# A change to a kernel

A Trainium2 kernel in raw Bass. Each change is traced through the code before it is run; then its result is given, and at the end why.

## The inputs

The reference program's inputs, by name, type and shape:

~~~text
x: float32 [16, 64, 256]
ctx_1024: float32 [16, 1601, 256]
L0_xattn_Wq: float32 [256, 1024]
L0_xattn_Wkv: float32 [256, 2048]
L0_xattn_Wo: float32 [1024, 256]
L0_xattn_ln_g: float32 [256]
L0_xattn_ln_b: float32 [256]
L0_attn_q_heads: float32 [256, 256]
L0_attn_k_heads: float32 [256, 256]
L0_attn_v_heads: float32 [256, 256]
L0_attn_output_proj: float32 [256, 256]
L0_ffn_Wgate: float32 [256, 8]
L0_ffn_bgate: float32 [8]
L0_ffn_W1: float32 [8, 256, 512]
L0_ffn_b1: float32 [8, 512]
L0_ffn_W2: float32 [8, 256, 512]
L0_ffn_b2: float32 [8, 512]
L0_ffn_Wg: float32 [8, 512, 512]
L0_ffn_bg: float32 [8, 512]
L0_ffn_Wl: float32 [8, 512, 512]
L0_ffn_bl: float32 [8, 512]
L0_ffn_W3: float32 [8, 512, 256]
L0_ffn_b3: float32 [8, 256]
~~~

## The kernel

This version passes the check below. Parts that the changes do not touch are left out, as marked.

~~~python
from contextlib import ExitStack
import concourse.bass as bass
from concourse import mybir
F32 = mybir.dt.float32
F32R = mybir.dt.float32r
U32 = mybir.dt.uint32
I32 = mybir.dt.int32
ALU = mybir.AluOpType
ACT = mybir.ActivationFunctionType
AX_X = mybir.AxisListType.X
P = 128
B, NQ, DIM = 16, 64, 256
NK = 1601
HEADS, DH = 16, 64
TOK = B * NQ
TT = TOK // P
DC = DIM // P
PAIRS = HEADS // 2
HALF = TOK // 2
UH = HEADS // 2
UQ = UH * NQ
UNITS = 2 * B
KT = -(-NK // P)
LAST = NK - (KT - 1) * P
# ... lines 25 to 31 stand in the diff
    if isinstance(value, int) and value <= 0:
        return
    eng.wait_ge(sem, value)
def rows(t):
    return LAST if t == KT - 1 else P
class LayerNorm:
    def __init__(self, nc, sb, ps, sem, tag, x, ident, halfpow, split, xn=None):
        self.nc, self.x, self.ident, self.halfpow, self.split = nc, x, ident, halfpow, split
        self.st = sb(f"{tag}_st", [P, TT, 6], F32)
        self.mv = sb(f"{tag}_mv", [P, TT, 2], F32)
        self.ve = sb(f"{tag}_ve", [P, TT], F32)
        self.rstd = sb(f"{tag}_rstd", [P, TT], F32)
        self.xn = sb(f"{tag}_xn", [P, TT, DIM], F32) if xn is None else xn
        if not split:
            self.hT = sb(f"{tag}_hT", [P, DC, TOK], F32)
        if split:
            self.hTh = sb(f"{tag}_hTh", [P, DC, TOK], F32R)
            self.hTl = sb(f"{tag}_hTl", [P, DC, TOK], F32R)
        self.ps = ps
        self.stats = sem(f"{tag}_stats")
        self.aggr = sem(f"{tag}_aggr")
        self.veps = sem(f"{tag}_veps")
        self.root = sem(f"{tag}_root")
        self.norm = sem(f"{tag}_norm")
        self.turned = sem(f"{tag}_turned")
        self.copied = sem(f"{tag}_copied")
        self.high = sem(f"{tag}_high")
        self.low = sem(f"{tag}_low")
# ... lines 60 to 100 left out
    def vector_low(self, v):
        for th in range(2):
            for c in range(DC):
                cols = slice(th * HALF, (th + 1) * HALF)
# ... lines 105 to 111 left out
def constants(nc, ident, ones, halfpow, res_x, x, zeroed, made, x_in):
    with nc.Block() as block:
        @block.gpsimd
        def _(pool):
# ... lines 116 to 119 left out
            pool.affine_select(out=ident[:, :], in_=ident[:, :], compare_op=ALU.not_equal, fill=1.0, base=0,
                               pattern=[[-1, P]], channel_multiplier=1).then_inc(made, 1)
# ... lines 122 to 128 left out
    def sem(name):
        kept.append(ctx.enter_context(nc.semaphore(name)))
        return kept[-1]
# ... lines 132 to 135 left out
class Context:
    def __init__(self, sb):
        self.raw = sb("raw", [P, KT, DIM], F32)
        self.nrm = sb("nrm", [P, KT, DIM], F32)
        self.st = sb("st", [P, KT, 6], F32)
        self.msum, self.mdif, self.vsum = (sb(n, [P, KT], F32) for n in ("msum", "mdif", "vsum"))
        self.ve, self.negmu = sb("ve", [P, KT], F32), sb("negmu", [P, KT], F32)
        self.rstd, self.shift = sb("rstd", [P, KT], F32), sb("shift", [P, KT], F32)
    def load(self, sp, ctx_in, n, t, arrived):
        sp.dma_start(self.raw[0:rows(t), t, :], ctx_in[n, t * P:t * P + rows(t), :]).then_inc(arrived, 16)
# ... lines 146 to 153 left out
    def vector_moments(self, v, c_mom, c_ve, before):
# ... lines 155 to 160 left out
        v.tensor_tensor(mdif[:, :], mdif[:, :], mdif[:, :], ALU.mult).then_inc(c_mom, 1)
        v.tensor_scalar(vsum[:, :], vsum[:, :], 1.0 / DIM, EPS, ALU.mult, ALU.add).then_inc(c_mom, 1)
        v.wait_ge(c_mom, 5 * before + 5)
        v.scalar_tensor_tensor(out=self.ve[:, :], in0=mdif[:, :], scalar=0.25, in1=vsum[:, :],
                               op0=ALU.mult, op1=ALU.add).then_inc(c_ve, 1)
    def pool_root(self, pool, halfpow, c_rstd, c_shift, before):
        pool.tensor_tensor(self.rstd[:, :], self.ve[:, :], halfpow[:, 0:KT], ALU.pow).then_inc(c_rstd, 1)
        pool.wait_ge(c_rstd, before + 1)
        pool.tensor_tensor(self.shift[:, :], self.negmu[:, :], self.rstd[:, :], ALU.mult).then_inc(c_shift, 1)
class Queries:
    def __init__(self, sb, sem):
        self.raw = sb("qr", [P, DC, UQ], F32)
        self.high = sb("qsh", [P, 2, DC, UQ], F32R)
        self.low = sb("qsl", [P, 2, DC, UQ], F32R)
        self.arrived, self.high_made, self.low_made = sem("q_in"), sem("qs_high"), sem("qs_low")
        self.stored = [sem(f"stored{n}") for n in range(STAGES)]
    def load(self, sp, QT, r, u):
        for c in range(DC):
            src = QT[u * PAIRS // 2:(u + 1) * PAIRS // 2, :, c, bass.ds(r, 1), :]
            sp.dma_start(self.raw[:, c, :].rearrange("p (k n) -> p k n", n=2 * NQ),
                         src.rearrange("k p a n -> p k (a n)")).then_inc(self.arrived, 16)
    def split_high(self, v, u, loads):
        v.wait_ge(self.arrived, 16 * DC * loads)
        v.tensor_copy(self.high[:, u], self.raw[:, :, :]).then_inc(self.high_made, 1)
    def split_low(self, v, u, loads):
# ... lines 186 to 191 stand in the diff
        sb = lambda n, s, d: ctx.enter_context(nc.sbuf_tensor(n, s, d))
        sem = collecting(nc, ctx, spent)
        bank = ctx.enter_context(nc.psum_tensor("q_banks", [P, 8, HALF], F32))
        ln = LayerNorm(nc, sb, bank[:, 0:4, :], sem, "ln1", res_x, ident, halfpow, True)
        wq = sb("wq", [P, DC, HEADS * DH], F32)
        wqh = sb("wqh", [P, DC, HEADS * DH], F32R)
        wql = sb("wql", [P, DC, HEADS * DH], F32R)
        wk = sb("wk", [P, PAIRS, DIM], F32)
        gain_row = sb("gain_row", [P, DIM], F32)
        wk_sum, wk_less = sb("wk_sum", [P, PAIRS], F32), sb("wk_less", [P, PAIRS], F32)
# ... lines 202 to 206 left out
        wq_in, wk_in = [sem(f"wq_in{j}") for j in range(CUTS)], [sem(f"wk_in{j}") for j in range(2)]
        wq_high, wq_low = sem("wq_high"), sem("wq_low")
        row_in, wk_scaled, wk_summed, wk_meaned = sem("row_in"), sem("wk_scaled"), sem("wk_summed"), sem("wk_meaned")
# ... lines 210 to 225 left out
        with nc.Block() as block:
# ... lines 227 to 341 left out
            def _(v):
# ... lines 343 to 361 left out
                def low_queries(p):
                    for th in range(2):
                        cols = slice(th * HALF, (th + 1) * HALF)
# ... lines 365 to 409 left out
SLOTS = 2 * KT
LAG = KT + 8
# ... lines 412 to 414 left out
class Step:
    def __init__(self, r, c):
        self.r, self.c = r, c
# ... lines 418 to 424 left out
    def unit(self, start):
        c = self.c - start
        if c % KT:
            return None
        r = self.r + c // SLOTS
        if isinstance(r, int) and not 0 <= r < B:
            return None
        return r, c % SLOTS // KT
# ... lines 433 to 454 left out
def clock(eng, step):
    for c in range(-2 * SLOTS, 2 * SLOTS):
        step(Step(0, c))
    with eng.Fori(2, B - 2) as r:
        for c in range(SLOTS):
            step(Step(r, c))
    for c in range(4 * SLOTS):
        step(Step(B - 2, c))
def spread(start):
    return lambda t: start + 5 * t // 3
def value_weights(cx):
    return cx.raw[:, 0:DC * HEADS * DH // DIM, :].rearrange("p a b -> p (a b)").rearrange(
        "p (c h d) -> p c h d", c=DC, h=HEADS)
def output_weights(cx):
# ... lines 469 to 475 stand in the diff
        sem = collecting(nc, ctx, spent)
        raw, nrm, st, ve, negmu, rstd, shift = cx.raw, cx.nrm, cx.st, cx.ve, cx.negmu, cx.rstd, cx.shift
        ch = sb("ch", [P, KT, DIM], F32R)
        cl = sb("cl", [P, KT, DIM], F32R)
        th = sb("th", [P, KT, DC, P], F32R)
        tl = sb("tl", [P, KT, DC, P], F32R)
        qh, ql = first.high, first.low
        s = sb("s", [P, 2, KT, UQ], F32)
        ph = sb("ph", [P, RING, UQ], F32R)
        pl = sb("pl", [P, RING, UQ], F32R)
        top = sb("top", [P, UQ], F32)
        top_col_s = sb("top_col_s", [P, 4], F32)
        turned, rnow = cx.turned, sb("rnow", [P, KT], F32)
        o = sb("o", [P, 2, DC, UQ], F32)
        score = ps("score", [P, 2, UQ])
        acc = ps("acc", [P, 2, DC, UQ])
        misc = ps("misc", [P, 2, 4, P])
# ... lines 493 to 499 stand in the diff
        q_low, stored = first.low_made, first.stored
        scored, copied, maxed = sem("scored"), sem("copied"), sem("maxed")
        top_turned, top_col, top_spread = sem("top_turned"), sem("top_col"), sem("top_spread")
        shifted, expd, p_high, p_low = sem("shifted"), sem("expd"), sem("p_high"), sem("p_low")
        counting = sem("counting")
        multiplied, drained = sem("multiplied"), sem("drained")
        slot = lambda r, u, t: SLOTS * r + KT * u + t
        unit = lambda r, u: 2 * r + u
        tile = lambda n, t: KT * n + t
        at_norm, at_high, at_low = spread(-12), spread(-11), spread(-10)
        at_turned = lambda g: at_high(TG * g) - 6
        at_raw = lambda t: spread(-11)(t) - SLOTS
        at_stats = lambda t: t - 27
        at_root = -14
        at_rows, at_rows_low = spread(LAG - KT + 1), spread(LAG - KT + 2)
        def begins(r):
# ... lines 516 to 521 stand in the diff
            @block.sync
            def _(sp):
                def step(k):
                    for n, t in later(k.context(at_raw)):
                        wait(sp, c_norm, tile(n - 2, t) + 1)
                        cx.load(sp, ctx_in, n, t, raw_in[t])
                    for n, g in later(k.groups(at_turned)):
                        wait(sp, t_low, tile(n - 1, min(TG * (g + 1), KT)))
                        cx.load_turned(sp, turned_in, turned_last, n, g, turned_arrived[g])
                    if fetched(f := k.unit(-9)):
                        r, u = f
                        if begins(r) and u == 1:
                            for i, landed in enumerate(stored):
                                sp.wait_ge(landed, 64 * len(range(i, PAIRS, STAGES)))
                        sp.wait_ge(q_low, unit(r, u))
                        first.load(sp, QT, r, u)
                    if (f := k.unit(KT + LAG + 1)):
                        r, u = f
                        sp.wait_ge(drained, unit(r, u) + 1)
                        for c in range(DC):
# ... lines 542 to 558 stand in the diff
                pool.memset(cl[:, :, 0:1].bitcast(F32), 0.0).then_inc(counting, 1)
                clear(pool, earlier)
                def step(k):
                    for n, _ in later([(n, 0) for n in k.batch(at_root)]):
                        pool.wait_ge(c_ve, 2 * n)
# ... lines 564 to 569 stand in the diff
                pe.wait_ge(counting, 2)
                def step(k):
                    if (f := k.back(0)):
                        r, u, t = f
                        if t == 0:
                            pe.wait_ge(q_low, unit(r, u) + 1)
                        if u == 0:
                            pe.wait_ge(t_low, tile(r, t) + 1)
                        wait(pe, copied, slot(r, u, t) - 1)
# ... lines 579 to 582 left out
                        m.then_inc(scored, 1)
                    if (f := k.back(LAG)):
                        r, u, t = f
                        if t == 0:
                            wait(pe, drained, unit(r, u) - 1)
                        if u == 0:
                            pe.wait_ge(r_low, tile(r, t) + 1)
                        pe.wait_ge(p_low, slot(r, u, t) + 1)
# ... lines 591 to 596 left out
                    if (f := k.unit(KT + 1)):
                        r, u = f
                        pe.wait_ge(maxed, (KT - 1) * (unit(r, u) + 1))
                        wait(pe, shifted, KT * (unit(r, u) - 1))
                        for q in range(4):
                            m = pe.transpose(misc[:, u, q, :], top[:, q * P:(q + 1) * P], ident[:, :])
                        m.then_inc(top_turned, 1)
                    if (f := k.unit(KT + 3)):
                        r, u = f
                        pe.wait_ge(top_col, unit(r, u) + 1)
# ... lines 607 to 612 stand in the diff
                def step(k):
                    for n in k.batch(0):
                        if not isinstance(n, int) or n > 0:
                            act.wait_ge(c_shift, n)
                        wait(act, copied, SLOTS * n)
                        act.activation(rnow[:, :], rstd[:, :], ACT.Copy).then_inc(rated, 1)
                    if (f := k.back(LAG - 2)):
                        r, u, t = f
                        n = rows(t)
                        act.wait_ge(expd, slot(r, u, t) + 1)
                        wait(act, multiplied, slot(r, u, t) - (RING - 2))
                        act.activation(ph[0:n, ring(t), :], s[0:n, u, t, :], ACT.Copy).then_inc(p_high, 1)
# ... lines 625 to 629 left out
                    for n, t in later(k.context(at_norm)):
                        act.wait_ge(c_shift, n)
                        wait(act, r_low, tile(n - 1, t) + 1)
                        m = rows(t)
                        act.activation(nrm[0:m, t, :], raw[0:m, t, :], ACT.Identity, bias=shift[0:m, t:t + 1],
                                       scale=rstd[0:m, t:t + 1]).then_inc(c_norm, 1)
                    if (f := k.back(0)):
                        r, u, t = f
                        n = rows(t)
                        act.wait_ge(scored, slot(r, u, t) + 1)
                        if begins(r) and u == 1 and t == 0:
                            for i, landed in enumerate(stored):
                                act.wait_ge(landed, 64 * len(range(i, PAIRS, STAGES)))
                        wait(act, p_low, slot(r - 1, u, t) + 1)
                        if u == 0 and t == 0:
                            act.wait_ge(rated, r + 1)
                        act.activation(s[0:n, u, t, :], score[0:n, slot(0, u, t) % 2, :], ACT.Copy,
                                       scale=rnow[0:n, t:t + 1]).then_inc(copied, 1)
                    for n, t in k.context(at_high):
                        g = t // TG
                        if isinstance(n, int) and n == 0:
                            act.wait_ge(turned0[g], 16)
                        else:
                            act.wait_ge(turned_arrived[g], 16 * n)
                        wait(act, scored, slot(n - 1, 1, t) + 1)
                        m = rows(t)
                        act.activation(th[:, t, :, 0:m], turned[:, t, :, 0:m], ACT.Copy).then_inc(t_high, 1)
                    if (f := k.unit(KT + LAG)):
                        r, u = f
# ... lines 659 to 664 stand in the diff
                def step(k):
                    if (f := k.unit(KT + 2)):
                        r, u = f
                        v.wait_ge(top_turned, unit(r, u) + 1)
                        wait(v, top_spread, unit(r, u))
                        v.tensor_reduce(top_col_s[:, :], misc[:, u], AX_X, ALU.max).then_inc(top_col, 1)
                    if (f := k.back(LAG - 4)):
                        r, u, t = f
                        n = rows(t)
                        if t == 0:
                            v.wait_ge(top_spread, unit(r, u) + 1)
                        v.tensor_tensor(s[0:n, u, t, :], s[0:n, u, t, :], misc[0:n, u], ALU.subtract
                                        ).then_inc(shifted, 1)
                    if (f := k.back(LAG - 1)):
# ... lines 679 to 681 left out
                        v.tensor_tensor(pl[0:n, ring(t), :], s[0:n, u, t, :], ph[0:n, ring(t), :].bitcast(F32),
                                        ALU.subtract).then_inc(p_low, 1)
                    if (f := k.back(1)):
                        r, u, t = f
                        n = rows(t)
                        if t == 1:
                            wait(v, top_turned, unit(r, u))
                            v.wait_ge(copied, slot(r, u, t) + 1)
# ... lines 690 to 694 left out
                    if fetched(f := k.unit(-5)):
                        r, u = f
                        wait(v, scored, KT * (unit(r, u) - 1))
# ... lines 698 to 709 left out
                    for n, t in k.context(at_low):
                        m = rows(t)
                        v.wait_ge(t_high, tile(n, t) + 1)
                        v.tensor_tensor(tl[:, t, :, 0:m], turned[:, t, :, 0:m], th[:, t, :, 0:m].bitcast(F32),
                                        ALU.subtract).then_inc(t_low, 1)
                    for n, t in k.context(at_rows_low):
                        m = rows(t)
                        v.wait_ge(r_high, tile(n, t) + 1)
                        v.tensor_tensor(cl[0:m, t, 1:DIM], nrm[0:m, t, 1:DIM], ch[0:m, t, 1:DIM].bitcast(F32),
                                        ALU.subtract).then_inc(r_low, 1)
                    for n, t in k.context(at_rows):
                        m = rows(t)
# ... lines 722 to 807 stand in the diff
                        j = 2 * p + t
                        pe.wait_ge(at_in[j % ATS], 16 * (j // ATS + 1))
                        for c in range(DC):
                            for hh in range(2):
                                m = pe.matmul(pv[hh * DH:(hh + 1) * DH, t, :],
                                              wf[:, c, (2 * p + hh) * DH:(2 * p + hh + 1) * DH],
# ... lines 814 to 827 stand in the diff
                    if p + 1 < PAIRS:
                        values(p + 1)
                    if p == 0:
                        pe.wait_ge(wo_low, 1)
                    for i in range(TT):
                        if i % (TT // 2) == 0:
                            pe.wait_ge(v_low, 2 * p + i // (TT // 2) + 1)
                        w = slice(i * P, (i + 1) * P)
                        m = three_passes(pe, po[:, i, :], vh[:, p % 2, w], vl[:, p % 2, w], woh[:, p, :], wol[:, p, :],
                                         p == 0 and i % 2 == 0, p == PAIRS - 1, skip_group_check=True)
                        if p == PAIRS - 1:
                            m.then_inc(out_made, 1)
                        elif i == TT - 1:
# ... lines 841 to 852 stand in the diff
                        wait(act, v_scaled, 2 * p + t)
                        act.activation(iv[:, :], pi[:, t, :], ACT.Copy).then_inc(i_copied, 1)
                        act.wait_ge(v_scaled, 2 * p + t + 1)
                        if p >= 2:
# ... lines 857 to 876 stand in the diff
                        v.wait_ge(i_copied, 2 * p + t + 1)
                        v.wait_ge(v_made, 2 * p + t + 1)
                        wait(v, v_low, 2 * p + t)
                        v.tensor_tensor(vu[:, :], pv[:, t, :], iv[:, :], ALU.mult).then_inc(v_scaled, 1)
# ... lines 881 to 891 stand in the diff
def self_attention(nc, res_x, ident, halfpow, Wqkv, WoT, XG):
    with ExitStack() as ctx:
        sb = lambda n, s, d: ctx.enter_context(nc.sbuf_tensor(n, s, d))
        sem = lambda n: ctx.enter_context(nc.semaphore(n))
        bank = ctx.enter_context(nc.psum_tensor("s_banks", [P, 8, HALF], F32))
        ln = LayerNorm(nc, sb, bank[:, 0:4, :], sem, "ln2", res_x, ident, halfpow, False)
        w = sb("w_qkv", [P, 3, DC, DIM], F32)
        wo = sb("w_so", [P, DC, DIM], F32)
        qT = sb("s_qT", [P, DC, TOK], F32)
        vb = sb("s_vb", [P, B, SPAIRS, 2 * SD], F32)
# ... lines 902 to 912 left out
        w_in, wo_in, nil_set, cleared = sem("s_w_in"), sem("s_wo_in"), sem("s_nil_set"), sem("s_cleared")
        g1, g2, g3, cast, v_zero = sem("s_g1"), sem("s_g2"), sem("s_g3"), sem("s_cast"), sem("s_v_zero")
        q_made, q_copied, k_made, k_laid = sem("s_q_made"), sem("s_q_copied"), sem("s_k_made"), sem("s_k_laid")
        k_laid0, v_made, v_laid = sem("s_k_laid0"), sem("s_v_made"), sem("s_v_laid")
        scored, topped, shifted, expd, summed, inverted, normed = (
            sem("s_scored"), sem("s_topped"), sem("s_shifted"), sem("s_expd"), sem("s_summed"), sem("s_inverted"),
            sem("s_normed"))
        turned, a_copied, o_made, o_copied, y_made, added = (sem("s_turned"), sem("s_a_copied"), sem("s_o_made"),
# ... lines 921 to 923 left out
        with nc.Block() as block:
            @block.sync
            def _(sp):
# ... lines 927 to 930 left out
                flat = XG.rearrange("(p n m) d -> p n (m d)", p=P, n=pieces)
# ... lines 932 to 936 left out
            def _(pool):
# ... lines 938 to 941 left out
                pool.affine_select(out=mine8[:, :], in_=mine8[:, :], compare_op=ALU.is_ge, fill=0.0, base=0,
                                   pattern=[[-SD, 8]], channel_multiplier=1).then_inc(g2, 1)
                pool.affine_select(out=above[:, :], in_=above[:, :], compare_op=ALU.is_ge, fill=-1e30, base=0,
                                   pattern=[[-1, NQ]], channel_multiplier=1).then_inc(g2, 1)
                pool.affine_select(out=above2[:, :], in_=above2[:, :], compare_op=ALU.is_ge, fill=-1e30, base=-NQ,
                                   pattern=[[-1, NQ]], channel_multiplier=1).then_inc(g2, 1)
                pool.wait_ge(g2, 3)
                pool.affine_select(out=mine8[:, :], in_=mine8[:, :], compare_op=ALU.is_ge, fill=0.0, base=SD - 1,
                                   pattern=[[SD, 8]], channel_multiplier=-1).then_inc(g2, 1)
# ... lines 951 to 1127 left out
            def _(v):
# ... lines 1129 to 1148 left out
                def invert(i):
                    v.wait_ge(expd, i + 1)
                    if i >= 2:
                        v.wait_ge(inverted, i - 1)
                        v.wait_ge(normed, i - 1)
                    v.tensor_reduce(tot[:, i % 2], s[:, i % 4], AX_X, ALU.add).then_inc(summed, 1)
                    v.wait_ge(summed, i + 1)
                    v.reciprocal(inv[:, i % 2], tot[:, i % 2]).then_inc(inverted, 1)
# ... lines 1157 to 1172 left out
E, F = 8, 512
FC = F // P
TOP = 2
# ... lines 1176 to 1178 left out
BIASES = 4 * FC
def route(nc, res_x, ident, ones, halfpow, Wgate, bgate, xn, share, comb, place, placef, spots, owner, earlier):
    with ExitStack() as ctx:
        sb = lambda n, s, d: ctx.enter_context(nc.sbuf_tensor(n, s, d))
        ps = lambda n, s: ctx.enter_context(nc.psum_tensor(n, s, F32))
        sem = lambda n: ctx.enter_context(nc.semaphore(n))
# ... lines 1185 to 1189 left out
        before = sb("r_before", [P, P], F32)
# ... lines 1191 to 1194 left out
        which = sb("r_which", [P, TT, 8], U32)
# ... lines 1196 to 1205 left out
        ends = sb("r_ends", [P, 4, E], F32)
        base = sb("r_base", [P, E], F32)
# ... lines 1208 to 1222 left out
        at, n = {}, 0
# ... lines 1224 to 1351 left out
def experts(nc, res_x, ident, W1, W2, Wg, Wl, W3, Bias, b3, XG, YG, xn, share, comb, place, placef, spots, owner, out):
    with ExitStack() as ctx:
        sb = lambda n, s, d: ctx.enter_context(nc.sbuf_tensor(n, s, d))
        ps = lambda n, s: ctx.enter_context(nc.psum_tensor(n, s, F32))
        sem = lambda n: ctx.enter_context(nc.semaphore(n))
# ... lines 1357 to 1362 left out
        bias = sb("e_bias", [P, 2, BIASES], F32)
# ... lines 1364 to 1382 left out
        py = ps("py", [P, MT // P, DIM])
# ... lines 1384 to 1386 left out
        x_in, bx_in, bg_in = ([sem(f"e_{n}{b}") for b in range(2)] for n in ("x_in", "bx_in", "bg_in"))
# ... lines 1388 to 1390 left out
        turned, x_high, x_low = sem("e_turned"), sem("e_x_high"), sem("e_x_low")
# ... lines 1392 to 1417 left out
        with nc.Block() as block:
# ... lines 1419 to 1482 left out
            def _(pe):
                def first(i, b, h):
# ... lines 1485 to 1546 left out
            def _(act):
                def first(i):
# ... lines 1549 to 1575 left out
                def step(i, b, h):
# ... lines 1577 to 1580 left out
                    if on(i + 1):
                        for f in range(FC):
# ... lines 1583 to 1586 left out
                            act.activation(x1[:, f % 2, :], pp[:, f, 0, :], ACT.Identity,
                                           bias=bias[:, 1 - b, f:f + 1]).then_inc(x1_done, 1)
# ... lines 1589 to 1601 left out
                    if on(i):
                        for f in range(FC):
# ... lines 1604 to 1607 left out
                            act.activation(tanh[:, f % 2, :], pp[:, f, 0, :], ACT.Tanh, scale=0.5,
                                           bias=halfg[:, b, f:f + 1]).then_inc(tanh_done, 1)
                            act.activation(g[:, f % 2, :], pp[:, f, 0, :], ACT.Identity,
                                           bias=bias[:, b, 2 * FC + f:2 * FC + f + 1]).then_inc(g_done, 1)
# ... lines 1612 to 1621 left out
            def _(v):
                def first(i):
# ... lines 1624 to 1700 left out
    with ExitStack() as ctx:
        sem = lambda n: ctx.enter_context(nc.semaphore(n))
        got = ctx.enter_context(nc.sbuf_tensor("f_got", [P, TT, TOP, DIM], F32))
        half = ctx.enter_context(nc.sbuf_tensor("f_half", [P, TOP, TT], F32))
# ... lines 1705 to 1712 left out
        with nc.Block() as block:
# ... lines 1714 to 1752 left out
            def _(sp):
                sp.dma_start(b3s[:, :], b3).then_inc(b3_in, 16)
                to = out.rearrange("b q d -> (b q) d").rearrange("(i p) d -> p i d", p=P)
                for i in range(TT):
                    sp.wait_ge(mixed, TOP * (i + 1))
                    sp.dma_start(to[:, i, :], res_x[:, i, :]).then_inc(stored, 16)
                sp.wait_ge(stored, 16 * TT)
def layer(nc, x, ctx_in, turned_in, turned_last, g_row, Wq, WkT, Wv, Wo, ln_g, ln_b, Wqkv, WoT, Wgate, bgate, W1, W2, Wg, Wl, W3, Bias, b3, out):
    scratch = lambda n, s: nc.dram_tensor(n, s, F32, kind="Internal").ap()
    QT = scratch("queries_scratch", (PAIRS, P, DC, B, 2 * NQ))
    OT = scratch("outputs_scratch", (PAIRS, P, DC, B, 2 * NQ))
    IV = scratch("inverse_scratch", (PAIRS, B, 2 * NQ))
    XG = scratch("routed_scratch", (ROWS, DIM))
    YG = scratch("expert_scratch", (ROWS, DIM))
    with ExitStack() as ctx:
        sb = lambda n, s, d: ctx.enter_context(nc.sbuf_tensor(n, s, d))
        sem = lambda n: ctx.enter_context(nc.semaphore(n))
        ident, ones, halfpow = sb("ident", [P, P], F32), sb("ones", [P, P], F32), sb("halfpow", [P, 16], F32)
        res_x = sb("res_x", [P, TT, DIM], F32)
# ... lines 1772 to 1774 left out
        x_in = [sem(f"x_in{j}") for j in range(TT // 2)]
        constants(nc, ident, ones, halfpow, res_x, x, sem("zeroed"), sem("made"), x_in)
        spent, spent2, spent3 = [], [], []
        with ExitStack() as rows_ctx:
            cx = Context(lambda n, s, d: rows_ctx.enter_context(nc.sbuf_tensor(n, s, d)))
            gain = rows_ctx.enter_context(nc.sbuf_tensor("gain", [P, DC], F32))
# ... lines 1781 to 1792 stand in the diff
        xn = sb("xn", [P, TT, DIM], F32)
        route(nc, res_x, ident, ones, halfpow, Wgate, bgate, xn, share, comb, place, placef, spots, owner, spent3)
        experts(nc, res_x, ident, W1, W2, Wg, Wl, W3, Bias, b3, XG, YG, xn, share, comb, place, placef, spots, owner, out)
def kernel(x, ctx_1024, L0_xattn_Wq, L0_xattn_Wkv, L0_xattn_Wo, L0_xattn_ln_g, L0_xattn_ln_b, L0_attn_q_heads,
           L0_attn_k_heads, L0_attn_v_heads, L0_attn_output_proj, L0_ffn_Wgate, L0_ffn_bgate, L0_ffn_W1, L0_ffn_b1,
# ... lines 1798 to 1803 left out
    turned = ctx_1024.transpose(0, 2, 1).reshape(B, DC, P, NK)
# ... lines 1805 to 1828 left out
~~~

## The check

Each version is built for the chip and then run in the instruction-level simulator with its race detector on. The run must end, and the outputs must be finite and agree with the reference within bounds. A version can fail by a data race, a semaphore race, a deadlock, NaN or inf, wrong values, a read of memory that it has not written, or a refusal by the build. The simulator fills memory that was never written with NaN and refuses most reads of bytes that still belong to an earlier tile.

## Change 1, to the kernel above

~~~diff
--- before.py
+++ after.py
@@ -25,7 +25,8 @@
 TG = 4
 GROUPS = -(-KT // TG)
 EPS = 1e-5
-STAGES, CUTS = 3, 4
+STAGES, CUTS, ATS = 3, 4, 4
+HELD = 2 * KT * DIM + HEADS * DH + 2 * P + 16 + 2 * TOK + HALF + ATS * DC * HALF * 2
 ROWS_BEHIND = {(5, 1): (0, 3), (6, 0): (3, 6), (6, 1): (6, 9), (7, 0): (9, 11), (7, 1): (11, KT)}
 SCALE = DH ** -0.5
 def wait(eng, sem, value):
@@ -186,6 +187,47 @@
         v.wait_ge(self.high_made, loads)
         v.tensor_tensor(self.low[:, u], self.raw[:, :, :], self.high[:, u].bitcast(F32), ALU.subtract
                         ).then_inc(self.low_made, 1)
+class Outputs:
+    def __init__(self, sb, sem):
+        sb("held_rows", [P, 2 * KT * DIM], F32)
+        self.first_row = sb("first_row", [P, HEADS * DH], F32)
+        self.sums, self.inverse = sb("sums", [P, P], F32), sb("parts_of_one", [P, P], F32)
+        self.gain0 = sb("gain0", [P, 16], F32)
+        self.rows = sb("ir", [PAIRS, 2, TOK], F32)
+        self.whose = sb("whose_r", [PAIRS, PAIRS // 2, P], F32R)
+        self.at = sb("at", [P, ATS, DC, B // 2, P], F32)
+        self.weights_in, self.wo_in, self.row_in, self.folded = sem("weights_in"), sem("wo_in"), sem("row_in"), sem("folded")
+        self.ones_made, self.first_cut, self.both_cut = sem("ones_made"), sem("first_cut"), sem("both_cut")
+        self.whose_made, self.row_scaled = sem("whose_made"), sem("row_scaled")
+        self.bias_made, self.bias_set = sem("bias_made"), sem("bias_set")
+        self.sums_in, self.inverted = sem("sums_in"), sem("inverted")
+        self.parts_out, self.parts_in = sem("parts_out"), sem("parts_in")
+        self.at_in = [sem(f"at_in{a}") for a in range(ATS)]
+        self.landed = [sem("o_out0"), sem("o_out1")]
+    def load(self, sp, OT, j):
+        p, t = j // 2, j % 2
+        sp.dma_start(self.at[:, j % ATS], OT[p, :, :, t * B // 2:(t + 1) * B // 2, :]).then_inc(self.at_in[j % ATS], 16)
+    def load_sums(self, sp, OT, half):
+        for p in range(half * PAIRS // 2, (half + 1) * PAIRS // 2):
+            sp.dma_start(self.sums[p * B:(p + 1) * B, :], OT[p, 0, 0]).then_inc(self.sums_in, 16)
+    def invert(self, v, half):
+        w = slice(half * P // 2, (half + 1) * P // 2)
+        v.wait_ge(self.sums_in, 16 * PAIRS // 2 * (half + 1))
+        v.reciprocal(self.inverse[w, :], self.sums[w, :]).then_inc(self.inverted, 1)
+    def store_inverse(self, sp, IV, half):
+        w = slice(half * PAIRS // 2, (half + 1) * PAIRS // 2)
+        sp.wait_ge(self.inverted, half + 1)
+        sp.dma_start(IV[w].rearrange("k b n -> (k b) n"), self.inverse[half * P // 2:(half + 1) * P // 2, :]
+                     ).then_inc(self.parts_out, 16)
+    def load_rows(self, sp, IV, half):
+        sp.wait_ge(self.parts_out, 16 * (half + 1))
+        sp.wait_ge(self.whose_made, 1)
+        for p in range(PAIRS // 2):
+            for hh in range(2):
+                r = 2 * p + hh
+                sp.dma_start(self.rows[r:r + 1, half, :].rearrange("k (b t) -> k b t", t=NQ),
+                             IV[half * PAIRS // 2 + p:half * PAIRS // 2 + p + 1, :, hh * NQ:(hh + 1) * NQ]
+                             ).then_inc(self.parts_in, 16)
 def queries(nc, res_x, x_in, ident, halfpow, Wq, WkT, QT, ctx_in, turned_in, turned_last, cx, gain, bias, ln_g, ln_b,
             g_row, gb_in, turned0, first, spent):
     with ExitStack() as ctx:
@@ -469,7 +511,8 @@
     return cx.nrm[:, 0:PAIRS, :]
 def inverse_rows(cx):
     return cx.nrm[:, PAIRS:PAIRS + 2, :].rearrange("p a b -> p (a b)")
-def attend(nc, ident, halfpow, ctx_in, turned_in, turned_last, cx, QT, OT, Wv, Wo, weights_in, turned0, first, earlier, spent):
+def attend(nc, ident, halfpow, ctx_in, turned_in, turned_last, cx, QT, OT, IV, Wv, Wo, g_row, gain, bias, turned0, first, outs,
+           earlier, spent):
     with ExitStack() as ctx:
         sb = lambda n, s, d: ctx.enter_context(nc.sbuf_tensor(n, s, d))
         ps = lambda n, s: ctx.enter_context(nc.psum_tensor(n, s, F32))
@@ -493,7 +536,7 @@
         raw_in = [sem(f"raw_in{t}") for t in range(KT)]
         turned_arrived = [sem(f"turned_in{g}") for g in range(GROUPS)]
         rated = sem("rated")
-        o_out = [sem("o_out0"), sem("o_out1")]
+        o_out, weights_in = outs.landed, outs.weights_in
         c_stats, c_mom, c_ve, c_rstd, c_shift = sem("c_stats"), sem("c_mom"), sem("c_ve"), sem("c_rstd"), sem("c_shift")
         c_norm = sem("c_norm")
         t_high, t_low, r_high, r_low = sem("t_high"), sem("t_low"), sem("r_high"), sem("r_low")
@@ -516,6 +559,8 @@
             return isinstance(r, int) and r == 0
         def fetched(f):
             return f and not (begins(f[0]) and f[1] == 0)
+        def ends(f, u):
+            return f and isinstance(f[0], int) and f == (B - 1, u)
         def later(found):
             return [f for f in found if not (isinstance(f[0], int) and f[0] == 0)]
         with nc.Block() as block:
@@ -542,17 +587,30 @@
                             dst = OT[u * PAIRS // 2:(u + 1) * PAIRS // 2, :, c, bass.ds(r, 1), :]
                             sp.dma_start(dst.rearrange("k p a n -> p k (a n)"),
                                          o[:, u, c, :].rearrange("p (k n) -> p k n", n=2 * NQ)).then_inc(o_out[u], 16)
-                        if isinstance(r, int) and r == B - 1 and u == 0:
-                            sp.wait_ge(c_norm, KT * (B - 1))
-                            sp.dma_start(value_weights(cx), Wv.rearrange("(c p) (h d) -> p c h d", p=P, d=DH)
-                                         ).then_inc(weights_in, 16)
-                            sp.wait_ge(r_low, KT * B)
-                            sp.dma_start(output_weights(cx), Wo.rearrange("(j p) d -> p j d", p=P)
-                                         ).then_inc(weights_in, 16)
+                    if ends(k.unit(KT + 1), 0):
+                        sp.wait_ge(c_norm, KT * (B - 1))
+                        sp.dma_start(value_weights(cx), Wv.rearrange("(c p) (h d) -> p c h d", p=P, d=DH)
+                                     ).then_inc(weights_in, 16)
+                    if ends(k.unit(KT + 2), 1):
+                        sp.wait_ge(scored, KT * UNITS)
+                        sp.dma_start(outs.first_row[:, :], Wv[0:1, :].broadcast_to([P, HEADS * DH])).then_inc(outs.row_in, 16)
+                        sp.dma_start(outs.gain0[:, 0:1], g_row.rearrange("(a d) -> a d", a=1)[:, 0:1].broadcast_to([P, 1])
+                                     ).then_inc(outs.row_in, 16)
+                        sp.wait_ge(r_low, KT * B)
+                        sp.dma_start(output_weights(cx), Wo.rearrange("(j p) d -> p j d", p=P)
+                                     ).then_inc(outs.wo_in, 16)
+                    if ends(k.unit(KT + LAG + 2), 0):
+                        sp.wait_ge(o_out[0], 16 * DC * B)
+                        sp.wait_ge(p_low, SLOTS * B - KT)
+                        outs.load_sums(sp, OT, 0)
+                        for j in range(ATS):
+                            outs.load(sp, OT, j)
+                    if ends(k.unit(KT + LAG - 2), 1):
+                        outs.store_inverse(sp, IV, 0)
+                        outs.load_rows(sp, IV, 0)
                 clock(sp, step)
-                for u in range(2):
-                    sp.wait_ge(o_out[u], 16 * DC * B)
-                sp.wait_ge(weights_in, 32)
+                sp.wait_ge(outs.wo_in, 16)
+                sp.wait_ge(outs.parts_in, 16 * PAIRS)
             @block.gpsimd
             def _(pool):
                 pool.memset(ch[:, :, 0:1].bitcast(F32), 1.0).then_inc(counting, 1)
@@ -564,6 +622,33 @@
                         wait(pool, c_norm, KT * (n - 1))
                         pool.wait_ge(rated, n)
                         cx.pool_root(pool, halfpow, c_rstd, c_shift, n - 1)
+                    if ends(k.unit(KT + 2), 1):
+                        fold()
+                def fold():
+                    picks = outs.rows[:, 0, 0:HALF]
+                    pool.wait_ge(scored, KT * UNITS)
+                    pool.memset(picks, 1.0).then_inc(outs.ones_made, 1)
+                    pool.wait_ge(outs.ones_made, 1)
+                    pool.affine_select(out=picks, in_=picks, compare_op=ALU.is_ge, fill=0.0, base=0,
+                                       pattern=[[1, HALF]], channel_multiplier=-DH).then_inc(outs.first_cut, 1)
+                    pool.wait_ge(outs.first_cut, 1)
+                    pool.affine_select(out=picks, in_=picks, compare_op=ALU.is_ge, fill=0.0, base=DH - 1,
+                                       pattern=[[-1, HALF]], channel_multiplier=DH).then_inc(outs.both_cut, 1)
+                    pool.wait_ge(outs.both_cut, 1)
+                    pool.tensor_copy(outs.whose[:, :, :], picks.rearrange("r (k j) -> r k j", k=PAIRS // 2)
+                                     ).then_inc(outs.whose_made, 1)
+                    flat = value_weights(cx).rearrange("p c h d -> p c (h d)")
+                    pool.wait_ge(outs.row_in, 32)
+                    pool.tensor_scalar(outs.first_row[:, :], outs.first_row[:, :], outs.gain0[:, 0:1], None, ALU.mult
+                                       ).then_inc(outs.row_scaled, 1)
+                    pool.wait_ge(outs.bias_made, 2)
+                    for c in range(DC):
+                        pool.tensor_scalar(flat[:, c, :], flat[:, c, :], gain[:, c:c + 1], None, ALU.mult
+                                           ).then_inc(outs.row_scaled, 1)
+                    for c in range(DC):
+                        pool.wait_ge(outs.row_scaled, c + 2)
+                        pool.tensor_tensor(flat[:, c, :], flat[:, c, :], outs.first_row[:, :], ALU.subtract
+                                           ).then_inc(outs.folded, 1)
                 clock(pool, step)
             @block.tensor
             def _(pe):
@@ -607,6 +692,15 @@
                         for q in range(4):
                             m = pe.transpose(misc[:, u, q, :], top_col_s[:, q:q + 1].broadcast_to([P, P]), ident[:, :])
                         m.then_inc(top_spread, 1)
+                    if ends(k.unit(KT + 3), 1):
+                        flat = value_weights(cx).rearrange("p c h d -> p c (h d)")
+                        pe.wait_ge(weights_in, 16)
+                        pe.wait_ge(copied, SLOTS * B)
+                        for n in range(2):
+                            for c in range(DC):
+                                m = pe.matmul(score[0:1, n, :], bias[:, c:c + 1], flat[:, c, n * UQ:(n + 1) * UQ],
+                                              start=c == 0, stop=c == DC - 1)
+                            m.then_inc(outs.bias_made, 1)
                 clock(pe, step)
             @block.scalar
             def _(act):
@@ -659,6 +753,10 @@
                         act.wait_ge(multiplied, KT * (unit(r, u) + 1))
                         wait(act, o_out[u], 16 * DC * r)
                         act.activation(o[:, u], acc[:, u], ACT.Copy).then_inc(drained, 1)
+                    if ends(k.unit(KT + LAG - 3), 1):
+                        act.wait_ge(outs.folded, DC)
+                        act.wait_ge(outs.bias_made, 2)
+                        act.activation(value_weights(cx).rearrange("p c h d -> p c (h d)")[0:1, 0, :], score[0:1, :, :], ACT.Copy).then_inc(outs.bias_set, 1)
                 clock(act, step)
             @block.vector
             def _(v):
@@ -722,86 +820,50 @@
                         wait(v, c_norm, tile(n - 1, t) + 1)
                         wait(v, multiplied, slot(n - 1, 1, t) + 1)
                         v.tensor_copy(ch[0:m, t, 1:DIM], nrm[0:m, t, 1:DIM]).then_inc(r_high, 1)
+                    if ends(k.unit(KT + LAG - 4), 1):
+                        outs.invert(v, 0)
                 clock(v, step)
-def project_out(nc, res_x, cx, gain, bias, ones, OT, IV, earlier, spent):
+def project_out(nc, res_x, cx, OT, IV, outs, earlier, spent):
     with ExitStack() as ctx:
         sb = lambda n, s, d: ctx.enter_context(nc.sbuf_tensor(n, s, d))
         ps = lambda n, s: ctx.enter_context(nc.psum_tensor(n, s, F32))
         sem = collecting(nc, ctx, spent)
-        wv, wo = value_weights(cx), output_weights(cx)
-        wf = sb("wf", [P, DC, HEADS * DH], F32)
+        wo, at, at_in = output_weights(cx), outs.at, outs.at_in
+        wf = value_weights(cx).rearrange("p c h d -> p c (h d)")
+        sb("held", [P, HELD], F32)
         woh = sb("woh", [P, PAIRS, DIM], F32R)
         wol = sb("wol", [P, PAIRS, DIM], F32R)
-        at = sb("at", [P, ATS, DC, B // 2, 2 * NQ], F32)
         vh = sb("vh", [P, 2, TOK], F32R)
         vl = sb("vl", [P, 2, TOK], F32R)
-        whose_r = sb("whose_r", [HEADS, PAIRS, 2 * DH], F32R)
-        sums, parts_of_one = sb("sums", [P, 2 * NQ], F32), sb("parts_of_one", [P, 2 * NQ], F32)
-        ir, irh, irl = sb("ir", [HEADS, TOK], F32), sb("irh", [HEADS, TOK], F32R), sb("irl", [HEADS, TOK], F32R)
+        irh, irl = sb("irh", [PAIRS, 2, TOK], F32R), sb("irl", [PAIRS, 2, TOK], F32R)
         vu, iv = sb("vu", [P, HALF], F32), inverse_rows(cx)
         pv = ps("pv", [P, 2, HALF])
         pi = ps("pi", [P, 2, HALF])
         po = ps("po", [P, TT, DIM])
-        ones_made, first_cut, both_cut, whose_made = sem("ones_made"), sem("first_cut"), sem("both_cut"), sem("whose_made")
-        sums_in, inverted, parts_out, parts_in = sem("sums_in"), sem("inverted"), sem("parts_out"), sem("parts_in")
         parts_high, parts_low = sem("parts_high"), sem("parts_low")
         i_made, i_copied, v_scaled = sem("i_made"), sem("i_copied"), sem("v_scaled")
         wo_high, wo_low = sem("wo_high"), sem("wo_low")
-        at_in = [sem(f"at_in{a}") for a in range(ATS)]
         v_made, v_high, v_low, out_made, added = (sem("v_made"), sem("v_high"), sem("v_low"), sem("out_made"),
                                                   sem("added"))
         out_used = sem("out_used")
-        first_made, bias_made, folded, bias_set = sem("first_made"), sem("bias_made"), sem("folded"), sem("bias_set")
-        flat = wv.rearrange("p c h d -> p c (h d)")
         with nc.Block() as block:
             @block.sync
             def _(sp):
-                for p in range(PAIRS):
-                    sp.dma_start(sums[p * B:(p + 1) * B, :], OT[p, 0, 0]).then_inc(sums_in, 16)
-                for p in range(PAIRS):
-                    for t in range(2):
-                        j = 2 * p + t
-                        if j == 2:
-                            sp.wait_ge(inverted, 1)
-                            sp.dma_start(IV.rearrange("k b n -> (k b) n"), parts_of_one[:, :]).then_inc(parts_out, 16)
-                            sp.wait_ge(parts_out, 16)
-                            sp.wait_ge(whose_made, 1)
-                            for hh in range(2):
-                                sp.dma_start(ir[hh * PAIRS:(hh + 1) * PAIRS, :].rearrange("k (b t) -> k b t", t=NQ),
-                                             IV[:, :, hh * NQ:(hh + 1) * NQ]).then_inc(parts_in, 16)
-                        if j >= ATS:
-                            sp.wait_ge(v_made, j - ATS + 1)
-                        sp.dma_start(at[:, j % ATS], OT[p, :, :, t * B // 2:(t + 1) * B // 2, :]
-                                     ).then_inc(at_in[j % ATS], 16)
+                sp.wait_ge(outs.landed[1], 16 * DC * B)
+                outs.load_sums(sp, OT, 1)
+                for j in range(ATS, 2 * PAIRS):
+                    if j == 6:
+                        outs.store_inverse(sp, IV, 1)
+                    if j == 8:
+                        outs.load_rows(sp, IV, 1)
+                    sp.wait_ge(v_made, j - ATS + 1)
+                    outs.load(sp, OT, j)
             @block.gpsimd
             def _(pool):
-                pool.memset(ir[:, :], 1.0).then_inc(ones_made, 1)
-                pool.wait_ge(ones_made, 1)
-                pool.affine_select(out=ir[:, :], in_=ir[:, :], compare_op=ALU.is_ge, fill=0.0, base=0,
-                                   pattern=[[1, HEADS * DH]], channel_multiplier=-DH).then_inc(first_cut, 1)
-                pool.wait_ge(first_cut, 1)
-                pool.affine_select(out=ir[:, :], in_=ir[:, :], compare_op=ALU.is_ge, fill=0.0, base=DH - 1,
-                                   pattern=[[-1, HEADS * DH]], channel_multiplier=DH).then_inc(both_cut, 1)
-                pool.wait_ge(both_cut, 1)
-                pool.tensor_copy(whose_r.rearrange("r k (h j) -> r h k j", h=2),
-                                 ir.rearrange("r (h k j) -> r h k j", h=2, k=PAIRS)).then_inc(whose_made, 1)
                 clear(pool, earlier)
             @block.tensor
             def _(pe):
-                for n in range(2):
-                    cols = slice(n * HALF, (n + 1) * HALF)
-                    pe.matmul(pv[:, n, :], gain[0:1, 0:1].broadcast_to([1, P]), flat[0:1, 0, cols],
-                              start=True, stop=True).then_inc(first_made, 1)
-                for n in range(2):
-                    cols = slice(n * HALF, (n + 1) * HALF)
-                    for c in range(DC):
-                        m = pe.matmul(po[0:1, 2 * n:2 * n + 2, :], bias[:, c:c + 1], flat[:, c, cols],
-                                      start=c == 0, stop=c == DC - 1)
-                    m.then_inc(bias_made, 1)
                 def values(p):
-                    if p == 0:
-                        pe.wait_ge(folded, 2 * DC)
-                        pe.wait_ge(bias_set, 1)
                     for t in range(2):
                         if p >= 1:
                             pe.wait_ge(v_scaled, 2 * (p - 1) + t + 1)
@@ -814,14 +876,15 @@
                                               at[:, j % ATS, c, :, hh * NQ:(hh + 1) * NQ],
                                               start=c == 0, stop=c == DC - 1)
                         m.then_inc(v_made, 1)
+                    half, k = p // (PAIRS // 2), p % (PAIRS // 2)
                     for t in range(2):
-                        if p == 0 and t == 0:
-                            pe.wait_ge(parts_low, 1)
+                        if k == 0 and t == 0:
+                            pe.wait_ge(parts_low, half + 1)
                         if p >= 1:
                             pe.wait_ge(i_copied, 2 * (p - 1) + t + 1)
                         cols = slice(t * HALF, (t + 1) * HALF)
-                        pe.matmul(pi[:, t, :], whose_r[:, p, :], irl[:, cols], start=True, stop=False)
-                        pe.matmul(pi[:, t, :], whose_r[:, p, :], irh[:, cols], start=False, stop=True
+                        pe.matmul(pi[:, t, :], outs.whose[:, k, :], irl[:, half, cols], start=True, stop=False)
+                        pe.matmul(pi[:, t, :], outs.whose[:, k, :], irh[:, half, cols], start=False, stop=True
                                   ).then_inc(i_made, 1)
                 values(0)
                 for p in range(PAIRS):
@@ -841,12 +904,11 @@
                             m.then_inc(out_used, 1)
             @block.scalar
             def _(act):
+                def high_parts(half):
+                    act.wait_ge(outs.parts_in, 16 * PAIRS * (half + 1))
+                    act.activation(irh[:, half, :], outs.rows[:, half, :], ACT.Copy).then_inc(parts_high, 1)
+                high_parts(0)
                 act.activation(woh[:, :, :], wo[:, :, :], ACT.Copy).then_inc(wo_high, 1)
-                act.wait_ge(folded, 2)
-                act.wait_ge(bias_made, 2)
-                act.activation(wf[0:1, 0, :], po[0:1, 0:4, :], ACT.Copy).then_inc(bias_set, 1)
-                act.wait_ge(parts_in, 32)
-                act.activation(irh[:, :], ir[:, :], ACT.Copy).then_inc(parts_high, 1)
                 for p in range(PAIRS):
                     for t in range(2):
                         act.wait_ge(i_made, 2 * p + t + 1)
@@ -857,20 +919,18 @@
                             act.wait_ge(out_used, p - 1)
                         act.activation(vh[:, p % 2, t * HALF:(t + 1) * HALF], vu[:, :], ACT.Copy
                                        ).then_inc(v_high, 1)
+                    if p == 2:
+                        high_parts(1)
             @block.vector
             def _(v):
-                for c in range(DC):
-                    for n in range(2):
-                        cols = slice(n * HALF, (n + 1) * HALF)
-                        v.wait_ge(first_made, n + 1)
-                        v.scalar_tensor_tensor(out=wf[:, c, cols], in0=flat[:, c, cols], scalar=gain[:, c:c + 1],
-                                               in1=pv[:, n, :], op0=ALU.mult, op1=ALU.subtract).then_inc(folded, 1)
-                v.wait_ge(sums_in, 16 * PAIRS)
-                v.reciprocal(parts_of_one[:, :], sums[:, :]).then_inc(inverted, 1)
+                def low_parts(half):
+                    v.wait_ge(parts_high, half + 1)
+                    v.tensor_tensor(irl[:, half, :], outs.rows[:, half, :], irh[:, half, :].bitcast(F32), ALU.subtract
+                                    ).then_inc(parts_low, 1)
+                low_parts(0)
+                outs.invert(v, 1)
                 v.wait_ge(wo_high, 1)
                 v.tensor_tensor(wol[:, :, :], wo[:, :, :], woh[:, :, :].bitcast(F32), ALU.subtract).then_inc(wo_low, 1)
-                v.wait_ge(parts_high, 1)
-                v.tensor_tensor(irl[:, :], ir[:, :], irh[:, :].bitcast(F32), ALU.subtract).then_inc(parts_low, 1)
                 for p in range(PAIRS):
                     for t in range(2):
                         cols = slice(t * HALF, (t + 1) * HALF)
@@ -881,11 +941,12 @@
                         v.wait_ge(v_high, 2 * p + t + 1)
                         v.tensor_tensor(vl[:, p % 2, cols], vu[:, :], vh[:, p % 2, cols].bitcast(F32),
                                         ALU.subtract).then_inc(v_low, 1)
+                    if p == 2:
+                        low_parts(1)
                 for i in range(TT):
                     v.wait_ge(out_made, (i | 1) + 1)
                     v.tensor_tensor(res_x[:, i, :], res_x[:, i, :], po[:, i, :], ALU.add).then_inc(added, 1)
                 v.wait_ge(added, TT)
-ATS = 4
 SH, SD = 16, 16
 SPAIRS = SH // 2
 SG = 4
@@ -1781,12 +1842,14 @@
             bias = rows_ctx.enter_context(nc.sbuf_tensor("bias", [P, DC], F32))
             turned0 = [sem(f"turned0_{g}") for g in range(GROUPS)]
             first = Queries(lambda n, s, d: rows_ctx.enter_context(nc.sbuf_tensor(n, s, d)), sem)
-            with nc.sbuf_tensor("turned", [P, KT, DC, P], F32) as cx.turned:
-                queries(nc, res_x, x_in, ident, halfpow, Wq, WkT, QT, ctx_in, turned_in, turned_last, cx, gain, bias,
-                        ln_g, ln_b, g_row, sem("gb_in"), turned0, first, spent)
-                attend(nc, ident, halfpow, ctx_in, turned_in, turned_last, cx, QT, OT, Wv, Wo, sem("weights_in"),
-                       turned0, first, spent, spent2)
-            project_out(nc, res_x, cx, gain, bias, ones, OT, IV, spent2, spent3)
+            cx.turned = rows_ctx.enter_context(nc.sbuf_tensor("turned", [P, KT, DC, P], F32))
+            queries(nc, res_x, x_in, ident, halfpow, Wq, WkT, QT, ctx_in, turned_in, turned_last, cx, gain, bias,
+                    ln_g, ln_b, g_row, sem("gb_in"), turned0, first, spent)
+            with ExitStack() as late:
+                outs = Outputs(lambda n, s, d: late.enter_context(nc.sbuf_tensor(n, s, d)), sem)
+            attend(nc, ident, halfpow, ctx_in, turned_in, turned_last, cx, QT, OT, IV, Wv, Wo, g_row, gain, bias, turned0, first,
+                   outs, spent, spent2)
+            project_out(nc, res_x, cx, OT, IV, outs, spent2, spent3)
         self_attention(nc, res_x, ident, halfpow, Wqkv, WoT, XG)
         comb = sb("comb", [P, TT, E], F32)
         placef, spots = sb("placef", [P, TOP, TT], F32), sb("spots", [P, MT], F32)
~~~

### Trace

1. Hunks in order.
 - Constants: `ATS` moves up and `HELD` is new.
 - `Outputs`: buffers `held_rows`, `first_row`, `sums`, `parts_of_one`, `gain0`, `ir`, `whose_r`, `at`, 21 semaphores, and helpers.
 - `attend` signature. `o_out` and `weights_in` now come from `outs`. `ends` is added.
 - SP: weight, row, sum, `at` and inverse-row loads inside the clock; new final waits.
 - Pool: `fold`. PE: a bias matmul into `score`. ACT: the `bias_set` copy. DVE: `invert(v, 0)`.
 - `project_out`: `held`, `wf` as a view of `raw`, `irh`/`irl` as [8, 2, 1024], the inverse in two halves; the fold and bias blocks are removed.
 - `layer`: `turned` lives in `rows_ctx`; `outs` is allocated in a stack that closes before `attend`.

2. Addresses, in fp32 elements per partition after `turned`, KT = 13. `Outputs`: `held_rows` 0–6656, `first_row` –7680, `sums` –7808, inverse –7936, `gain0` –7952, `rows` –10000, `whose` –10512, `at` (4·2·8·128 = 8192) –18704. `HELD` = 6656+1024+256+16+2048+512+8192 = 18704, equal. `attend` starts at the same place: `ch`, `cl` 0–6656, `th` –9984, `tl` –13312, `s` –26624. So `first_row`, `sums`, `gain0` and most of `rows` lie in `th`; the rest of `rows`, `whose` and the head of `at` lie in `tl`; the rest of `at` lies in `s[:, 0]` (19968 ends it). The aliasing is deliberate, so each first write needs an order.

3. Do `ends` branches fire once? The last loop is `Step(B - 2, c)` with c in 0..103. Unit (15,0) with start x fires at c = 26+x, unit (15,1) at 39+x. The largest are 26+36 = 62 and 39+35 = 74. In `Fori`, r is symbolic and `isinstance` rejects it; the first loop stays far below 15. Each fires once. Below, c counts from the start of unit (15,0).

4. Writes over `th`/`tl`. SP at c = 28 does `sp.wait_ge(scored, KT * UNITS)` = 416, every score matmul, before `first_row` and `gain0`. Pool's `fold` also waits for 416 before `memset(picks, 1.0)`. DVE's reads of `th` precede `t_low`, which PE awaited. The `sums` and `at` loads follow on SP at c = 36, after its own 416 wait. Ordered.

5. Writes over `s[:, 0]`. `sp.wait_ge(p_low, SLOTS * B - KT)` = 403; slot (15,0,12) is 402, so 403 counts its completion. `p_low` is the last reader of that tile; the maximum, shift, exponent and `p_high` reads precede it. Unit (15,1) uses `s[:, 1]`. Closed.

6. `raw` and `nrm`. Wv overwrites `raw` tiles 0–7 at c = 14 after `c_norm` ≥ 195, all of contexts 1..15. Wo overwrites `nrm[:, 0:8]` after `r_low` ≥ 208. That last `r_low` comes at DVE's c = 30 while SP waits at c = 28. Does DVE need SP meanwhile? The next SP duty for others is the (15,0) store at c = 35; the (14,1) store was at 22 and the last QT load at 4. No cycle.

7. Fold and bias. PE at c = 29 waits `weights_in` 16 and `copied` 416, so both `score` banks are drained; each output is [1, 512], one bank, one group per bank, and `acc` is in other banks. The bias uses the unscaled `flat`: Pool waits `bias_made` 2 before scaling it in place. `row_scaled` becomes 1 for the row, 2 and 3 for the chunks; subtraction c waits c+2. Result: flat·gain − g0·row0, as the removed `scalar_tensor_tensor` gave with `gain[0:1, 0:1]`. This takes `g_row[0]` to equal `gain[0,0]`; the loading lines are left out. All Pool operands are SBUF, so the Trainium skill's ban on GpSimd in PSUM is kept.

8. ACT at c = 44 waits `folded` 2 and `bias_made` 2, then writes row 0 of chunk 0. Nobody waits on `bias_set`. Is the first `values(0)` read of `wf` ordered? After it ACT issues the final `drained` copy at c = 47; the Trainium skill's PSUM page calls the ScalarE queue strict FIFO. SP waits `drained` 32 at c = 48 and leaves the block after it. The write is therefore behind an awaited later completion and the block's end.

9. Deadlock in the tail. SP at 36 waits `o_out[0]` 512, from the store issued at 35. DVE `invert` at 43 waits `sums_in` 64, four DMAs issued at 36. SP at 45 waits `inverted` 1, then `parts_out` 16, then `whose_made`. Pool's chain needs `scored`, `row_in` (issued before SP's `r_low` wait) and PE's c = 29. ACT at 44 needs that same chain. SP's store of (15,1) at 48 is needed by none of them. No cycle.

10. Half-inverse values. `picks` keeps j with 64r ≤ j ≤ 64r+63, so `whose[:, k, :]` selects rows 2k and 2k+1; `load_rows` writes r = 2p+hh from IV pair half·4+p. These match. `load_rows` issues 8 DMAs, 128 counts, as `parts_in` 16·PAIRS demands. Half 0's rows overwrite `picks` only after `whose_made`. Pairs 0–3 belong to u = 0, so the first four `at` loads (pairs 0, 1) and `load_sums(0)` need only `landed[0]`.

11. The (15,1) output DMAs may still read `o[:, 1]` when `project_out` starts. Its buffers: `held` 18704, `woh`, `wol`, `vh`, `vl` –26896, `irh` –28944, `irl` –30992, `vu` –31504. `o[:, 1]` starts at about 26624+1024·RING+512+17+1024; RING is not printed. At 4 it is about 32273, clear of everything. At 3 it is 31237, so only `vu` overlaps; DVE writes `vu` after `invert(1)`, whose `sums_in` 128 follows SP's wait on `landed[1]`. Ordered either way.

12. `project_out` loops. j = 4, 5 need `v_made` 1, 2, made from slots loaded earlier. Before j = 6 SP needs `inverted` 2: DVE reaches it after `low_parts(0)`, with parts already in. j = 6, 7 need `v_made` 3, 4. Before j = 8 `load_rows(1)` raises `parts_in` to 256; ACT takes it after p = 2, DVE after p = 2, PE in `values(4)` waits `parts_low` 2. j = 15 needs `v_made` 12. Each `at_in` slot is reloaded only after `v_made` shows its previous count was awaited. No cycle or shared count.

13. Space: `project_out` ends at 31504 above `turned`, below `attend`'s end for RING 4 (about 33297), with the same base. The `outs` semaphores are not in `spent`, so no clear meets their late increments. The name `row_in` also occurs in `queries`, whose stack has closed; nothing printed makes that a fault.

14. Forecast: no fault traced. The riskiest access is the `at` load over `s[:, 0]` and `tl`, closed by `sp.wait_ge(p_low, SLOTS * B - KT)` and the earlier `scored` wait. Residual doubt lies in using released tensors and in the repeated name. The version should pass.

Verdict before the run: it passes the check (chance of passing: 75 in 100).

### Result

The version passed the check.

## Why change 1 passed

A near version failed with a semaphore race:

~~~text
SemaphoreRace: SP (I-1463) increments semaphore 154:weights_in from 16 to 32 and is not ordered after PE (I-3713)'s wait for it >= 16, which can be met by SP (I-1455) (incremented it to 16) and also by this update: on hardware the wait may pass after either.
~~~

From that version to this one:

~~~diff
--- before.py
+++ after.py
@@ -197,5 +197,5 @@
         self.whose = sb("whose_r", [PAIRS, PAIRS // 2, P], F32R)
         self.at = sb("at", [P, ATS, DC, B // 2, P], F32)
-        self.weights_in, self.row_in, self.folded = sem("weights_in"), sem("row_in"), sem("folded")
+        self.weights_in, self.wo_in, self.row_in, self.folded = sem("weights_in"), sem("wo_in"), sem("row_in"), sem("folded")
         self.ones_made, self.first_cut, self.both_cut = sem("ones_made"), sem("first_cut"), sem("both_cut")
         self.whose_made, self.row_scaled = sem("whose_made"), sem("row_scaled")
@@ -599,5 +599,5 @@
                         sp.wait_ge(r_low, KT * B)
                         sp.dma_start(output_weights(cx), Wo.rearrange("(j p) d -> p j d", p=P)
-                                     ).then_inc(weights_in, 16)
+                                     ).then_inc(outs.wo_in, 16)
                     if ends(k.unit(KT + LAG + 2), 0):
                         sp.wait_ge(o_out[0], 16 * DC * B)
@@ -610,5 +610,5 @@
                         outs.load_rows(sp, IV, 0)
                 clock(sp, step)
-                sp.wait_ge(weights_in, 32)
+                sp.wait_ge(outs.wo_in, 16)
                 sp.wait_ge(outs.parts_in, 16 * PAIRS)
             @block.gpsimd
~~~

The easiest place to break was the completion count for the value weights. SP issues Wv into `raw` with `.then_inc(weights_in, 16)`, and later issues Wo into `nrm`. PE's bias block does `pe.wait_ge(weights_in, 16)` before its matmuls read `flat`.

In the near version Wo also raised `weights_in`. Nothing orders that second increment after PE's wait or after the Wv load's increment, because SP's Wo load waits only on `scored` and `r_low`. The message says this directly: SP (I-1463) takes `weights_in` from 16 to 32, unordered with PE (I-3713)'s wait for 16, which I-1455 should meet. I-1455 is the Wv load and I-1463 the Wo load, as the differing lines show.

Here Wo uses `.then_inc(outs.wo_in, 16)`, and the end waits `sp.wait_ge(outs.wo_in, 16)`. So `weights_in` receives one increment and 16 can mean only Wv. The rule comes from the message. The Trainium skill's DMA page gives the hardware reason: two DMAs in flight on one semaphore can fill a count before the first has fully landed.

The other new overlaps hold through `scored` 416, `p_low` 403 and `landed[1]` 512.

The trace in hindsight. The forecast was right, but no step tested the count that the near version broke. Step 7 cites "PE at c = 29 waits `weights_in` 16" without asking who else raises it. Steps 4 to 6 close the memory overlaps.

Step 3 is false in "39+35 = 74": the last `ends` branch for u = 1 starts at KT + LAG - 2 = 32, so it fires at 39+32 = 71; 35 is the store's start.

Step 11 is false in "At 3 it is 31237": it is about 26624+3072+529+1024 = 31249, which still overlaps only `vu`.

Step 7 rested on left-out loading of `gain`, and step 11 on the unprinted RING. The pass settles, for the checker, the doubts about released tensors and the repeated name.

To carry over. When a change adds an early wait on a semaphore that two DMAs used to share, check that no later DMA can raise it ordered neither after that wait nor after the increments that the wait counts, or give each DMA that is awaited on its own a separate semaphore.
